# A change to a kernel

A Trainium2 kernel in raw Bass. Each change is traced through the code before it is run; then its result is given, and at the end why.

## The inputs

From the reference program:

~~~python
kernel_name = 'mk_cond_seq_d4_seqx_r4_70ffb0'
~~~

The reference program's inputs, by name, type and shape:

~~~text
x: float32 [8, 512, 256]
cond_1024: float32 [8, 256]
condB_cfgscale: float32 [8]
L0_cond_wi: float32 [256, 256]
L0_cond_ni: float32 [256]
L0_cond_wf: float32 [256, 256]
L0_cond_nf: float32 [256]
L0_cond_wg: float32 [256, 256]
L0_cond_ng: float32 [256]
L0_cond_wo: float32 [256, 256]
L0_cond_no_: float32 [256]
L0_cond_gn: float32 [256]
L0_cond_wm1: float32 [2048, 256]
L0_cond_nm1: float32 [256]
L0_cond_wm2: float32 [256, 1024]
L0_cond_nm2: float32 [1024]
L0_cond_wa0: float32 [256, 256]
L0_cond_na0: float32 [256]
L0_cond_wa1: float32 [1792, 256]
L0_cond_na1: float32 [256]
L0_cond_wa2: float32 [256, 896]
L0_cond_na2: float32 [896]
L0_cond_wa3: float32 [1536, 256]
L0_cond_ba3: float32 [1536]
L0_cond_na3: float32 [256]
L0_cond_wr: float32 [1536]
L0_cond_wa4: float32 [1536, 1536]
L0_cond_ba4: float32 [1536]
L0_cond_na4: float32 [1536]
L1_cond_norm_in_w: float32 [256]
L1_cond_pre_w: float32 [256, 256]
L1_cond_harm_w: float32 [256, 16]
L1_cond_harm_b: float32 [256]
L1_cond_style_w: float32 [256, 256]
L1_cond_merge_w: float32 [256, 512]
L1_cond_merge_b: float32 [256]
L1_cond_ffn_w1: float32 [1024, 256]
L1_cond_ffn_b1: float32 [1024]
L1_cond_ffn_w2: float32 [256, 1024]
L1_cond_ffn_b2: float32 [256]
L1_cond_norm_out_w: float32 [256]
L2_cond_norm1_g: float32 [256]
L2_cond_norm1_b: float32 [256]
L2_cond_Wq: float32 [256, 256]
L2_cond_Wk: float32 [256, 256]
L2_cond_Wv: float32 [256, 256]
L2_cond_Wo: float32 [256, 256]
L2_cond_norm2_g: float32 [256]
L2_cond_norm2_b: float32 [256]
L2_cond_W1: float32 [256, 1024]
L2_cond_W2: float32 [1024, 256]
L2_cond_ada_W: float32 [256, 1536]
L2_cond_ada_b: float32 [1536]
L3_cond_Wm: float32 [256, 1536]
L3_cond_bm: float32 [1536]
L3_cond_Lam_re: float32 [64]
L3_cond_Lam_im: float32 [64]
L3_cond_B_re: float32 [64, 256]
L3_cond_B_im: float32 [64, 256]
L3_cond_C_re: float32 [256, 64]
L3_cond_C_im: float32 [256, 64]
L3_cond_D_diag: float32 [256]
L3_cond_log_step: float32 [64]
L3_cond_Wc: float32 [256, 512]
L3_cond_bc: float32 [512]
L3_cond_W1: float32 [256, 1024]
L3_cond_b1: float32 [1024]
L3_cond_W2: float32 [1024, 256]
L3_cond_b2: float32 [256]
~~~

## The kernel

This version passes the check below. Parts that the changes do not touch are left out, as marked.

~~~python
from contextlib import ExitStack
import concourse.bass as bass
from concourse import mybir
P = 128
ALU = mybir.AluOpType
ACT = mybir.ActivationFunctionType
AX = mybir.AxisListType
F32 = mybir.dt.float32
BF16 = mybir.dt.bfloat16
B, L, D = 8, 512, 256
T = L // P
KD = D // P
FF = 4 * D
KF = FF // P
ADA_H = 64 * ((int(D * 4.0 * 2 / 3) + 255) // 64)
OUT6 = 6 * D
ROUND = 12582912.0
class Signal:
    def __init__(self, nc, name, per=T, step=1, primed=0):
        self.sem = nc.alloc_semaphore(name)
        self.per, self.step, self.primed = per, step, primed
    def at(self, b, n):
        return b * (self.per * self.step) + (n + self.primed) * self.step
class Chain:
    def __init__(self, eng, sem, b=0, per=0):
        self.eng, self.sem, self.b, self.per, self.n = eng, sem, b, per, 0
    def link(self, instruction):
        self.n += 1
        instruction.then_inc(self.sem, 1)
        self.eng.wait_ge(self.sem, self.b * self.per + self.n if self.per else self.n)
    def close(self):
        assert self.n == self.per, (self.n, self.per)
class Small:
    def __init__(self, tile):
        self.tile, self.used = tile, 0
    def __call__(self, *shape):
        n = 1
        for d in shape:
            n *= d
        part = self.tile[:, self.used:self.used + n]
        self.used += n
        assert self.used <= self.tile.shape[1], self.used
        if len(shape) == 2:
            part = part.rearrange("p (a b) -> p a b", a=shape[0])
        return part
def tok(t):
    return slice(t * P, (t + 1) * P)
def tile_of(b, t):
    return bass.ds(b * (T * D) + t * D, D)
def mm(nc, out, pairs, **kw):
    for i, (w, m) in enumerate(pairs):
        last = nc.tensor.matmul(out, w, m, start=(i == 0), stop=(i == len(pairs) - 1), **kw)
    return last
def turn(nc, out, in_, ident):
    return nc.tensor.matmul(out, in_, ident, is_transpose=True, start=True, stop=True)
def row_of(v):
    return v.rearrange("(a n) -> a n", a=1)
COND_W = [("wa0", KD, D), ("wa1", KD, 2 * ADA_H), ("wa2", ADA_H // P, D), ("wa3", KD, OUT6), ("wa4", OUT6 // P, OUT6)]
MAIN_W = [("wi", KD, D), ("wf", KD, D), ("wg", KD, D), ("wo", KD, D), ("wm1", KD, 2 * FF), ("wm2", KF, D)]
K6 = OUT6 // P
KA = ADA_H // P
PIECE = OUT6
LOAD4 = 2
COND_N = ("na0", "na1", "na2", "na3", "na4")
VECTORS = (("na0", KD), ("na1", KD), ("na2", KA), ("na3", KD), ("na4", K6), ("wr", K6), ("ba3", K6))
WM1 = len(COND_W) + 4
BY_DVE = (0, 1, 2, 3)
def pieces_of(i):
    _, k, n = (COND_W + MAIN_W)[i]
    return [(a, min(a + PIECE, k * n)) for a in range(0, k * n, PIECE)]
def piece_number(i, j):
    return sum(len(pieces_of(q)) for q in range(i)) + j
def sign_number(i, j):
    return sum(len(pieces_of(q)) for q in range(len(BY_DVE), i)) + j
def setup(nc, io, main, mean, ident, mod0, arena_a, arena_b, arena_c, x_res, x_loaded):
    groups = COND_W + MAIN_W
    with ExitStack() as ctx:
        def sb(name, shape, dt=F32):
            return ctx.enter_context(nc.sbuf_tensor("su_" + name, shape, dt))
        def ps(name, shape):
            return ctx.enter_context(nc.psum_tensor("su_" + name, shape, F32))
        def sem(name):
            return nc.alloc_semaphore("su_" + name)
        size = [k * n for _, k, n in groups]
        raw4, raw_main = sb("raw4", [P, size[4]]), arena_b
        first4, tern, at = arena_c[:, 0:PIECE].bitcast(BF16), [], size[2]
# ... lines 87 to 89 left out
        raw, at = {2: arena_a[:, 0:size[2]], 4: raw4[:]}, 0
# ... lines 91 to 93 left out
        at = 0
# ... lines 95 to 98 left out
        def codes(i, a, z):
            if i == 4:
                return first4[:, a:z] if a < 2 * PIECE else raw4[:, a - 2 * PIECE:a - PIECE].bitcast(BF16)[:, 0:PIECE]
            return (tern[i] if i < 4 else main[i - 5])[:, a:z]
# ... lines 103 to 116 left out
        def col(name):
            a = 0
            for other, k in VECTORS:
                if other == name:
                    return cols[:, a:a + k].rearrange("p (k a) -> p k a", a=1).to_broadcast([P, k, B])
                a += k
        def by_k(tile, k):
            return tile[:, 0:k * B].rearrange("p (k b) -> p k b", k=k)
        def over_k(tile, k):
            return tile[:, 0:k * B].rearrange("p (k b) -> p b k", k=k)
        def every(tile, k):
            return tile[:, 0:B].rearrange("p (a b) -> p a b", a=1).to_broadcast([P, k, B])
# ... lines 129 to 145 left out
        with nc.Block() as block:
            @block.sync
            def _(sp):
                def weight(i):
                    name, k, _ = groups[i]
                    sp.dma_start(raw[i].rearrange("p (k n) -> p k n", k=k), io["L0_cond_" + name].rearrange("(k p) n -> p k n", p=P)).then_inc(loaded[i], 16)
# ... lines 152 to 185 left out
                def absolute(i, first, end):
                    nonlocal done
                    if i != 4:
                        act.wait_ge(loaded[i], 16)
                    for j in range(first, end):
                        a, z = pieces_of(i)[j]
                        if i == 4 and j % LOAD4 == 0:
                            act.wait_ge(loaded4[j // LOAD4], 16)
                        if done:
                            act.wait_ge(abs_summed, done)
                        ac.activation(junk[:, 0:z - a], raw[i][:, a:z], ACT.Abs, accum_out=parts[:, i, j:j + 1]).then_inc(abs_summed, 1)
                        done += 1
                def sign(i):
                    for j, (a, z) in enumerate(pieces_of(i)):
                        act.wait_ge(rounded, piece_number(i, j) + 1)
                        if i == 4 and j >= 2:
                            act.wait_ge(signed, sign_number(i, j - 2) + 1)
                        ac.activation(codes(i, a, z), raw[i][:, a:z], ACT.Sign, bias=back[:]).then_inc(signed, 1)
# ... lines 204 to 222 left out
                def total(i, many=1):
                    if many == 1:
                        pe.wait_ge(asum_ready, i + 1 if i < 5 else i - 3)
                        source = asum[:, i:i + 1]
                    else:
                        pe.wait_ge(abs_summed, piece_number(5, 0) + many)
                        source = parts[:, i:i + many, 0]
                    if i:
                        pe.wait_ge(mean_ready, i if i <= 5 else i - 3)
                    nc.tensor.matmul(ps_total[:, i:i + many], ones[:], source, start=True, stop=True).then_inc(total_ready, 1)
                def squares(n):
                    pe.wait_ge(sqk_ready, n + 1)
                    nc.tensor.matmul(ps_sum[0:B, 0:1], sqk[:], ones[:, 0:1], start=True, stop=True).then_inc(summed, 1)
                def largest(i):
                    pe.wait_ge(pmax_ready, i + 1)
                    turn(nc, ps_max[0:B, 0:P], pmax[:], ident[:]).then_inc(max_turned, 1)
                def spread(n, many):
                    pe.wait_ge(diag_ready, n + 1)
                    nc.tensor.matmul(ps_all[:, 0:many * B], ones[0:B, :], diag[:, 0:many * B], start=True, stop=True).then_inc(all_ready, 1)
                def product(i):
                    k, n = groups[i][1], groups[i][2]
                    pe.wait_ge(q_ready, i + 1)
                    pe.wait_ge(clipped_ready, piece_number(i + 1, 0))
                    if i == 0:
                        pe.wait_ge(cols_ready, 1)
                    for c in range(n // P):
                        last = mm(nc, ps_t[:, c * B:(c + 1) * B], [(tern[i][:, m * n + c * P:m * n + (c + 1) * P], q[:, m * B:(m + 1) * B]) for m in range(k)])
                    last.then_inc(y_ready, 1)
# ... lines 251 to 294 left out
            def _(dve):
                V = nc.vector
# ... lines 297 to 309 left out
                def absolute(i, j):
                    a, z = pieces_of(i)[j]
                    if j == 0:
                        dve.wait_ge(loaded[i], 16)
                    V.tensor_reduce(parts[:, i, j:j + 1], raw[i][:, a:z], AX.X, ALU.add, apply_absolute_value=True).then_inc(abs_summed_v, 1)
                def whole(i, j):
                    a, z = pieces_of(i)[j]
                    V.tensor_scalar(raw[i][:, a:z], raw[i][:, a:z], inv[:, i:i + 1], ROUND, ALU.mult, ALU.add).then_inc(rounded, 1)
                def low(i, j):
                    a, z = pieces_of(i)[j]
                    dve.wait_ge(rounded, piece_number(i, j) + 1)
                    V.tensor_scalar(codes(i, a, z), raw[i][:, a:z], ROUND, 1.0, ALU.subtract, ALU.min).then_inc(lowered, 1)
                def clipped(i, j):
                    a, z = pieces_of(i)[j]
                    dve.wait_ge(lowered, piece_number(i, j) + 1)
                    V.tensor_scalar(codes(i, a, z), codes(i, a, z), -1.0, None, ALU.max).then_inc(clipped_ready, 1)
                def ternary(i, first, end):
                    for j in range(first, end):
                        whole(i, j)
                        if j > first:
                            clipped(i, j - 1)
                        low(i, j)
                    clipped(i, end - 1)
                def squared(k, n):
                    V.tensor_tensor(sq[:, 0:k * B], h[:, 0:k * B], h[:, 0:k * B], ALU.mult).then_inc(sq_ready, 1)
                    dve.wait_ge(sq_ready, n + 1)
                    V.tensor_reduce(sqk[:], over_k(sq, k), AX.X, ALU.add).then_inc(sqk_ready, 1)
                def mean_square(k, n, eps):
                    dve.wait_ge(summed, n + 1)
                    V.tensor_scalar(ms[:], ps_sum[0:B, 0:1], 1.0 / (k * P), eps, ALU.mult, ALU.add).then_inc(ms_ready, 1)
                def front(i, n):
                    k = width[i]
                    squared(k, n)
                    V.tensor_tensor(by_k(xn, k), by_k(h, k), col(COND_N[i]), ALU.mult).then_inc(xn_ready, 1)
                    mean_square(k, n, 1e-8)
                    dve.wait_ge(xn_ready, i + 1)
                    V.tensor_reduce(pmax[:], over_k(xn, k), AX.X, ALU.max, apply_absolute_value=True).then_inc(pmax_ready, 1)
                def peak(i):
                    dve.wait_ge(max_turned, i + 1)
                    V.tensor_reduce(top[:], ps_max[0:B, 0:P], AX.X, ALU.max).then_inc(top_ready, 1)
# ... lines 350 to 365 left out
                def quantised(i, n):
                    k = width[i]
                    step = Chain(dve, qv_step, i, 2)
                    dve.wait_ge(all_ready, n + 1)
                    step.link(V.tensor_tensor(by_k(qv, k), by_k(xn, k), every(ps_all, k), ALU.mult))
                    step.link(V.tensor_scalar(qv[:, 0:k * B], qv[:, 0:k * B], ROUND, None, ALU.add))
                    V.tensor_scalar(q[:, 0:k * B], qv[:, 0:k * B], ROUND, None, ALU.subtract).then_inc(q_ready, 1)
                    step.close()
                    if i < 4:
                        V.tensor_copy(out5[:], ps_all[:, B:2 * B]).then_inc(out5_ready, 1)
                def taken(i):
                    k = groups[i][2] // P
                    dve.wait_ge(out5_ready, i + 1)
                    dve.wait_ge(y_ready, i + 1)
                    V.tensor_tensor(by_k(h, k), by_k(ps_t, k), every(out5, k), ALU.mult).then_inc(h_ready, 1)
                    dve.wait_ge(h_ready, i + 1)
# ... lines 382 to 462 left out
POOL_TILES = (0, 2)
SP_TURN = (
    ("load_gate", 0, -108), ("load_norm", 0, -106), ("mods", 0, -108), ("load_style", 0, -110), ("load_mlp", 0, -108), ("mods", 1, -108))
POOL_TURN = (
# ... lines 467 to 471 left out
ACT_TURN = (
# ... lines 473 to 483 left out
PE_TURN = (
# ... lines 485 to 494 left out
DVE_TURN = (
# ... lines 496 to 506 left out
SP_BESIDE = ((("dup", 0, 0), ("dup", 1, 0)), (("nkeep", 0, 0), ("nkeep", 1, 0)))
POOL_BESIDE = {
# ... lines 509 to 512 left out
ACT_BESIDE = {
# ... lines 514 to 524 left out
PE_BESIDE = {
# ... lines 526 to 557 left out
DVE_BESIDE = {
# ... lines 559 to 571 left out
H_AT, XW_AT = 0, T * FF
ARENA_A = T * FF + T * 3 * D
S5_AT = 3 * KD * D + KD * D + KD * FF + KF * D + 2 * T * D // 16
GU_AT, XT_AT, HT_AT = 0, KF * L, KF * L + KD * L
Z_AT = HT_AT + KD * L
Z2_AT = Z_AT + KD * (L + 3)
G_AT = Z2_AT + KD * (L + 2)
ARENA_B = G_AT + KD * L
MX_AT, MX2_AT, TH_AT, SG_AT = 0, T * D, 2 * T * D, 3 * T * D
ARENA_C = 4 * T * D
NS = 64
TWO_PI = 6.283185307179586
TWO_PI_HI = 6.28125
DOUBLINGS = L.bit_length() - 1
W_IN_AT, W_OUT_AT, COS_AT, SIN_AT = 0, D, 2 * D, 2 * D + L
DECAY_AT = 2 * D + 2 * L
PREP3 = DECAY_AT + 2
B2_AT, B1_AT = DECAY_AT + 2, DECAY_AT + 2 + D
GATE_AT = KD * FF + KF * D
def view(arena, at, *shape):
    n = 1
    for d in shape:
        n *= d
    part = arena[:, at:at + n]
    if len(shape) == 2:
        return part.rearrange("p (a b) -> p a b", a=shape[0])
    if len(shape) == 3:
        return part.rearrange("p (a b c) -> p a b c", a=shape[0], b=shape[1])
    return part
def attention_weights(arena):
    at, out = 0, {}
    for name, k, n in (("qkv", KD, 3 * D), ("o", KD, D), ("1", KD, FF), ("2", KF, D), ("cos", T, D // 16), ("sin", T, D // 16)):
        out[name] = view(arena, at, k, n)
        at += k * n
    assert at <= ARENA_A
    return out
def steps(table):
    first, last = min(-a for _, _, a in table), B + max(-a for _, _, a in table)
    for b in range(first, last):
        for stage, n, ahead in table:
            if 0 <= b + ahead < B:
                yield stage, n, b + ahead
def layers01(nc, io, w, mean, ident, mod0, style1, mods, mod2, mod3, skip3, prep3, arena_a, arena_b, arena_c, x_res, x_loaded, psum, att):
    H2 = io["c_harmonics"].shape[0]
    with ExitStack() as ctx:
        def sb(name, shape, dt=F32):
            return ctx.enter_context(nc.sbuf_tensor("l0_" + name, shape, dt))
        def sem(name):
            return nc.alloc_semaphore("l0_" + name)
        def sig(name, per=T, step=1):
            return Signal(nc, "l0_" + name, per, step)
# ... lines 623 to 660 left out
        at = 2304 + 2 * KD * OUT6
# ... lines 662 to 703 left out
        base_ready, merged, merge_ready, ssq4_ready, rstd4_ready, yn_ready = (
            sig("base_ready"), sig("merged"), sig("merge_ready"), sig("ssq4_ready"), sig("rstd4_ready", 1), sig("yn_ready"))
        turned4, hT_ready, f1_ready, gu_ready, f2_ready, x3_ready = (
            sig("turned4", KD), sig("hT_ready", KD), sig("f1_ready", KF), sig("gu_ready", KF), sig("f2_ready"), sig("x3_ready"))
        dve_step, pool_step = sem("dve_step"), sem("pool_step")
        small_loaded, weights_loaded, harm_halved, harm_done, tanh_ready = (
# ... lines 710 to 719 left out
        def x_tile(e, t):
            return x_res[:, (e * T + t) * D:(e * T + t + 1) * D]
        def two_banks(a):
            return psum[:, a:a + 2, :].rearrange("p a b -> p (a b)")
        def o_bank(t):
            return (2, 1, 0, 2)[t]
        with nc.Block() as block:
# ... lines 727 to 819 left out
                def root(out, sums, scale, eps, source, signal):
                    step.link(gp.tensor_scalar(sums, source, scale, eps, ALU.mult, ALU.add))
                    gp.tensor_tensor(out, sums, half[:, 0:T], ALU.pow).then_inc(signal.sem, 1)
# ... lines 823 to 981 left out
            def _(act):
                ac = nc.scalar
                def squares(e, t, source, out, done, scratch):
                    if t:
                        act.wait_ge(done.sem, done.at(e, t))
                    ac.activation(scratch[:], source, ACT.Square, accum_out=out[:, t:t + 1]).then_inc(done.sem, 1)
                for stage, t, e in steps(ACT_TURN):
# ... lines 989 to 1107 left out
                    elif stage == "gelu":
                        act.wait_ge(f1_ready.sem, f1_ready.at(e, t + 1))
                        if e:
                            act.wait_ge(f2_ready.sem, f2_ready.at(e - 1, T))
                        ac.activation(gu[:, t, :], psum[:, 6 + t % 2, :], ACT.Gelu, bias=b_f1[:, t:t + 1]).then_inc(gu_ready.sem, 1)
                    att.act(act, ACT_BESIDE.get((stage, t, e), ()))
            @block.tensor
            def _(pe):
                for stage, t, e in steps(PE_TURN):
# ... lines 1117 to 1208 left out
                        if e:
                            continue
                        source, cond, width, at = (w_ada, cT, 6 * KD, 0) if t == 0 else (w_m, condT, 6 * KD, 6 * KD)
                        if t == 0:
                            pe.wait_ge(ada_loaded, 16 * 8)
                            pe.wait_ge(cT_ready, 1)
                            pe.wait_ge(tanh_ready, KD)
                        else:
                            pe.wait_ge(wm_loaded, 16 * 6)
                            pe.wait_ge(rows_ready, 1)
                        for j in range(width):
                            mm(nc, psum[:, 7, (at + j) * B:(at + j + 1) * B], [(source[:, k, tok(j)], cond[:, k, :]) for k in range(KD)])
                        for j in range(2 * KD if t else 0):
                            mm(nc, psum[:, 7, (at + width + j) * B:(at + width + j + 1) * B], [(w_c[:, k, tok(j)], cond[:, k, :]) for k in range(KD)])
                        for i in range(2):
                            last = mm(nc, psum[0:B, 6, i * D:(i + 1) * D], [(cond[:, k, :], source[:, k, (3 * i + 2) * D:(3 * i + 3) * D]) for k in range(KD)])
                        last.then_inc(mods_done, 1)
                    elif stage == "s5p":
                        if e < B - 1:
                            continue
                        pe.wait_ge(bb_ready, 2)
                        for k in range(KD):
                            last = turn(nc, psum[:, 2, tok(k)], bb[:, tok(k)], ident[:])
                        last.then_inc(bb_turned, 1)
                        turn(nc, psum[0:2 * KD * B, 2, tok(KD)], skip_cols.rearrange("p a b -> p (a b)"), ident[:]).then_inc(bb_turned, 1)
                    elif stage == "turn":
                        pe.wait_ge(xn_ready.sem, xn_ready.at(e, T))
                        if t:
                            pe.wait_ge(xT_ready.sem, xT_ready.at(e, t))
                        elif e:
                            pe.wait_ge(hT_ready.sem, hT_ready.at(e - 1, KD))
                        else:
                            pe.wait_ge(row_ready, 1)
                        for i in range(T):
                            last = turn(nc, psum[:, 3, tok(i)], xn[:, i, tok(t)], ident[:])
                        last.then_inc(turned3.sem, 1)
                    elif stage == "pre":
                        pe.wait_ge(xT_ready.sem, xT_ready.at(e, KD))
                        if t:
                            pe.wait_ge(zc_ready.sem, zc_ready.at(e, t))
                        elif e == 0:
                            pe.wait_ge(weights_scaled, 2)
                        mm(nc, psum[:, 3, :], [(w_pre[:, k, tok(t)], xT[:, k, :]) for k in range(KD)]).then_inc(z_ready.sem, 1)
                    elif stage == "dots":
                        pe.wait_ge(gsq_ready.sem, gsq_ready.at(e, KD))
                        for i in range(T):
                            mm(nc, psum[:, 3, i:i + 1], [(g[:, k, tok(i)], styleT[:, k, e:e + 1]) for k in range(KD)])
                        for i in range(T):
                            last = mm(nc, psum[:, 3, T + i:T + i + 1], [(gsq[:, k, tok(i)], one[:]) for k in range(KD)])
                        last.then_inc(dots_ready.sem, 1)
                    elif stage == "merge":
                        if t:
                            pe.wait_ge(merge_ready.sem, merge_ready.at(e, t))
                        else:
                            pe.wait_ge(dots_taken.sem, dots_taken.at(e, 1))
                        mm(nc, psum[:, 3, 0:D], [(xT[:, k, tok(t)], w_merge[:, k, :]) for k in range(KD)])
                        mm(nc, psum[:, 3, D:2 * D], [(g[:, k, tok(t)], w_merge[:, KD + k, :]) for k in range(KD)]).then_inc(merged.sem, 1)
                    elif stage == "turn2":
                        pe.wait_ge(yn_ready.sem, yn_ready.at(e, T))
                        if t:
                            pe.wait_ge(hT_ready.sem, hT_ready.at(e, t))
                        for i in range(T):
                            last = turn(nc, psum[:, 3, tok(i)], y[:, i, tok(t)], ident[:])
                        last.then_inc(turned4.sem, 1)
                    elif stage == "f1":
                        if t >= 2:
                            pe.wait_ge(gu_ready.sem, gu_ready.at(e, t - 1))
                        else:
                            pe.wait_ge(hT_ready.sem, hT_ready.at(e, KD))
                            if e:
                                pe.wait_ge(x3_ready.sem, x3_ready.at(e - 1, 3 + t))
                            else:
                                pe.wait_ge(weights_scaled, 2 * KD)
                                pe.wait_ge(rows_ready, 2)
                        mm(nc, psum[:, 6 + t % 2, :], [(w_f1[:, k, tok(t)], hT[:, k, :]) for k in range(KD)]).then_inc(f1_ready.sem, 1)
                    elif stage == "f2":
                        i = t // 2
                        if t == 0:
                            pe.wait_ge(gu_ready.sem, gu_ready.at(e, KF))
                        elif t % 2 == 0 and i >= 2:
                            pe.wait_ge(x3_ready.sem, x3_ready.at(e, i - 1))
                        for f in range(t % 2 * T, t % 2 * T + T):
                            last = pe.matmul(psum[:, 6 + i % 2, 0:D], gu[:, f, tok(i)], w_f2[:, f, :], start=(f == 0), stop=(f == KF - 1))
                        if t % 2:
                            last.then_inc(f2_ready.sem, 1)
                    if (stage, t, e) == ("pre", 1, B - 1):
                        pe.wait_ge(x2_ready.sem, x2_ready.at(e, T))
                        pe.wait_ge(front_loaded, 16 * 5)
                    att.pe(pe, PE_BESIDE.get((stage, t, e), ()))
            @block.vector
            def _(dve):
                V = nc.vector
                step = Chain(dve, dve_step)
                def scales(amax, root, deq, qs, weight_mean, done):
                    step.link(V.tensor_tensor(deq[:], amax[:], root[:], ALU.mult))
                    step.link(V.tensor_scalar(deq[:], deq[:], 1e-5, 1.0 / 127.0, ALU.max, ALU.mult))
                    step.link(V.reciprocal(qs[:], deq[:]))
                    V.tensor_scalar(deq[:], deq[:], weight_mean, None, ALU.mult)
                    V.tensor_tensor(qs[:], qs[:], root[:], ALU.mult).then_inc(done.sem, 1)
                dve.wait_ge(x_loaded, 16)
                step.link(V.tensor_scalar(mean["ifg"][:, :, 1], mean["ifg"][:, :, 1], 0.5, None, ALU.mult))
                for stage, t, e in steps(DVE_TURN):
                    if stage == "stats":
                        if e:
                            dve.wait_ge(rstd_ready.sem, rstd_ready.at(e - 1, 1))
                        if t == 0:
                            for i in range(T):
                                last = V.bn_stats(bn[:, i, :], x_tile(e, i))
                            last.then_inc(bn_ready.sem, 1)
                        else:
                            dve.wait_ge(bn_ready.sem, bn_ready.at(e, 1))
                            for i in range(T):
                                V.bn_aggr(mv[:, i, :], bn[:, i, :]).then_inc(stats.sem, 1)
                    elif stage == "xw":
                        if e == 0 and t == 0:
                            dve.wait_ge(ifg_loaded, 16 * 3)
                        dve.wait_ge(mx_ready.sem, mx_ready.at(e, t + 1))
                        if e:
                            dve.wait_ge(turned.sem, turned.at(e - 1, t + 1))
                        V.tensor_tensor(xw[:, t, :, :], mx[:, t:t + 1, :].to_broadcast([P, 3, D]), n_ifg[:], ALU.mult).then_inc(xw_ready.sem, 1)
                    elif stage == "amax":
                        dve.wait_ge(xw_ready.sem, xw_ready.at(e, t + 1))
                        if e:
                            dve.wait_ge(qs_ready.sem, qs_ready.at(e - 1, 1))
                        V.tensor_reduce(amax[:, t, :], xw[:, t, :, :], AX.X, ALU.max, apply_absolute_value=True).then_inc(amax_ready.sem, 1)
                    elif stage == "qs":
                        dve.wait_ge(amax_ready.sem, amax_ready.at(e, T))
                        dve.wait_ge(rms_ready.sem, rms_ready.at(e, 1))
                        roots = rms[:].rearrange("p (t a) -> p t a", a=1).to_broadcast([P, T, 3])
                        step.link(V.tensor_tensor(deq[:], amax[:], roots, ALU.mult))
                        step.link(V.tensor_scalar(deq[:], deq[:], 1e-5, 1.0 / 127.0, ALU.max, ALU.mult))
                        step.link(V.reciprocal(qs[e % 2][:], deq[:]))
                        V.tensor_tensor(deqw[e % 2][:], deq[:], mean["ifg"].to_broadcast([P, T, 3]), ALU.mult)
                        V.tensor_tensor(qs[e % 2][:], qs[e % 2][:], roots, ALU.mult).then_inc(qs_ready.sem, 1)
                    elif stage == "qT":
                        dve.wait_ge(turned.sem, turned.at(e, t + 1))
                        if e or t >= 2:
                            dve.wait_ge(y_ready.sem, y_ready.at(e, t - 1))
                        V.tensor_scalar(qT[:, t % 2, :, :].rearrange("p a n -> p (a n)"), two_banks(0)[:, 0:3 * D], ROUND, None,
                                        ALU.subtract).then_inc(qT_ready.sem, 1)
                    elif stage == "niv":
                        dve.wait_ge(th_ready.sem, th_ready.at(e, t + 1))
                        V.scalar_tensor_tensor(out=si[:, t, :], in0=th[:, t, :], scalar=1.0, in1=si[:, t, :],
                                               op0=ALU.subtract, op1=ALU.mult).then_inc(niv_ready.sem, 1)
                    elif stage == "scan":
                        dve.wait_ge(fi_ready.sem, fi_ready.at(e, T))
                        for k in range(KD):
                            last = V.tensor_tensor_scan(oT[:, k, :], fT[:, k, :], iT[:, k, :], 0.0, ALU.mult, ALU.add)
                        last.then_inc(scanned.sem, 1)
                    elif stage == "u":
                        dve.wait_ge(ssqo_ready.sem, ssqo_ready.at(e, t + 1))
                        dve.wait_ge(sgn_ready.sem, sgn_ready.at(e, t + 1))
                        V.tensor_tensor(u[:, t, :], psum[:, o_bank(t), 0:D], sg[:, t, :], ALU.mult).then_inc(u_ready.sem, 1)
                    elif stage == "amaxo":
                        dve.wait_ge(xo_ready.sem, xo_ready.at(e, T))
                        V.tensor_reduce(amaxo[:], xo[:], AX.X, ALU.max, apply_absolute_value=True).then_inc(amaxo_ready.sem, 1)
# ... lines 1365 to 1472 left out
                        def all_batches(a, k):
                            return a.rearrange("p (k a) -> p k a", a=1).to_broadcast([P, k, B])
# ... lines 1475 to 1561 left out
HEADS, HD = 16, D // 16
SROWS = 6 * HD
MROWS = 3
HGROUP = 4
NG = HEADS // HGROUP
UNITS = HEADS * T
BLOCK = 2 * HD
VSTEP = HD + 1
PRE = 3 * HD
Q_ROWS = ((0, 0, 48), (48, 16, 16), (64, 0, 32))
K_ROWS = ((0, 0, 32), (32, 16, 16), (48, 0, 48))
COPIES = 2 * (len(Q_ROWS) + len(K_ROWS))
TURN = (
# ... lines 1575 to 1600 left out
TAIL = (
# ... lines 1602 to 1606 left out
def attention_order(b):
    return [(stage, n, b + ahead) for stage, n, ahead in (TAIL if b == B else TURN) if 0 <= b + ahead < B]
class Attention:
    def __init__(self, rest, sync, pool, act, pe, dve, next_loads):
        self.rest, self.sync, self.pool, self.act, self.pe, self.dve, self.next_loads = rest, sync, pool, act, pe, dve, next_loads
FRONT_TILES = (
# ... lines 1613 to 1615 left out
FRONT_BYTES = 49888
def front_tiles(nc):
    with ExitStack() as ctx:
        return {name: ctx.enter_context(nc.sbuf_tensor("l2_" + name, list(shape), dt)) for name, shape, dt in FRONT_TILES}
def attention(nc, io, ident, nT, mods, mod2, mod3, prep3, arena_a, arena_b, arena_c, x_res, psum, front):
    def sem(name):
        return nc.alloc_semaphore("l2_" + name)
    def sig(name, per=T, step=1):
        return Signal(nc, "l2_" + name, per, step)
# ... lines 1625 to 1652 left out
    proj_ready = add1_ready = x1_ready = stats2 = rstd2_ready = xn2_ready = turned2 = hT_ready = None
    f1_ready = gu_ready = f2_ready = add2_ready = x_ready = None
    def rest(sb):
        nonlocal prob, gu, tokens, turned_over
        nonlocal gate_loaded, next_loaded, st_ready, exp_ready, pv_ready, ou_ready, ou_turned, on_ready, on_turned, onT_ready
        nonlocal proj_ready, add1_ready, x1_ready, stats2, rstd2_ready, xn2_ready, turned2, hT_ready
        nonlocal f1_ready, gu_ready, f2_ready, add2_ready, x_ready
        v.append(sb("v1", [P, T, VSTEP * HEADS + BLOCK - VSTEP]))
        prob = sb("prob", [P, 2, T, L])
# ... lines 1662 to 1669 left out
        stats2, rstd2_ready, xn2_ready, turned2, hT_ready = sig("stats2"), sig("rstd2_ready", 1), sig("xn2_ready"), sig("turned2", KD), sig("hT_ready", KD)
        f1_ready, gu_ready, f2_ready, add2_ready, x_ready = sig("f1_ready", KF), sig("gu_ready", KF), sig("f2_ready"), sig("add2_ready"), sig("x_ready")
    def bf(a):
        return psum[:, a, :].bitcast(BF16)
    def x_tile(e, t):
        return x_res[:, (e * T + t) * D:(e * T + t + 1) * D]
    def value_bank(g):
        return 5 if g == NG - 1 else 6
    def mlp_bank(e, t):
        return 5 + t % 2 if e == B - 1 else 5 if t < 2 else 1
    def turn_bank(e, n):
        return n + (6 if e else 4)
    def qk_bank(e):
        return 6 if e else 4
    def v_bank(e):
        return 7 if e else 5
    def max_bank(e, n):
        return 5 if e == 0 and n < 2 else 7
# ... lines 1688 to 1735 left out
    def act(act, items):
        for stage, n, e in items:
# ... lines 1738 to 1755 left out
            elif stage == "f1":
                act.wait_ge(f1_ready.sem, f1_ready.at(e, n + 1))
                act.activation(gu[:, n, :], psum[:, 5 + n % 2, :], ACT.Gelu).then_inc(gu_ready.sem, 1)
            elif stage == "turn":
                act.wait_ge(turned.sem, turned.at(e, n + 1))
# ... lines 1761 to 1768 left out
                values = v[e % 2][:, n, 0:HEADS * VSTEP].rearrange("p (h c) -> p h c", c=VSTEP)[:, :, 0:HD]
                act.activation(values, psum[:, v_bank(e), 0:D].rearrange("p (h d) -> p h d", h=HEADS), ACT.Copy).then_inc(v_ready.sem, 1)
            elif stage in ("qturn", "kturn"):
                i = 0 if stage == "qturn" else 1
                if n == 0 and e:
                    act.wait_ge(dup_loaded.sem, dup_loaded.at(e, 0))
                act.wait_ge(qk_turned.sem, qk_turned.at(e, 2 * n + i + 1))
                act.activation(early[0:2 * PRE, i, :, tok(n)], bf(0)[0:2 * PRE, :].rearrange("p (h n) -> p h n", h=8),
                               ACT.Copy).then_inc(early_ready.sem, 1)
    def pe(pe, items):
        for stage, n, e in items:
            if stage == "st":
                s, j = n // HGROUP, n % HGROUP
                if e < 2 and n == 0:
                    pe.wait_ge(ones_ready, e + 1)
                if s % T == 0 and j == 0:
                    pe.wait_ge(nm_loaded.sem, nm_loaded.at(e, MROWS * (s // T + 1)))
                if n >= 2 or e:
                    pe.wait_ge(exp_ready.sem, exp_ready.at(e, n - 1))
                head = s // T * HGROUP + j
                pe.matmul(psum[:, 2 + n % 2, :], kT[e % 2][:, head, tok(s % T)], qT[e % 2][:, head, :], start=True, stop=True).then_inc(st_ready.sem, 1)
            elif stage == "pv":
                g, kt = n // T, n % T
                pe.wait_ge(exp_ready.sem, exp_ready.at(e, HGROUP * (n + 1)))
                if kt == 0 and (g or e):
                    pe.wait_ge(ou_ready.sem, ou_ready.at(e, g))
                for j in range(HGROUP):
                    at = (g * HGROUP + j) * VSTEP
                    last = pe.matmul(psum[j * BLOCK:(j + 1) * BLOCK, 4, :], v[e % 2][:, kt, at:at + BLOCK], prob[:, n % 2, j, :],
                                     start=(kt == 0), stop=(kt == T - 1), tile_position=(0, j * BLOCK))
                last.then_inc(pv_ready.sem, 1)
            elif stage == "outurn":
                pe.wait_ge(ou_ready.sem, ou_ready.at(e, n + 1))
                if n == 0 and e:
                    pe.wait_ge(gu_ready.sem, gu_ready.at(e - 1, KF))
                elif n == 0:
                    pe.wait_ge(r_ready.sem, r_ready.at(e + 1, T))
                elif n == NG - 1 and e:
                    pe.wait_ge(add2_ready.sem, add2_ready.at(e - 1, 2))
                elif n == 1:
                    pe.wait_ge(on_ready.sem, on_ready.at(e, 1))
                elif n == 2:
                    pe.wait_ge(onT_ready.sem, onT_ready.at(e, 1))
                for t in range(T):
                    last = turn(nc, psum[:, value_bank(n), tok(t)], ou[:, tok(t)], ident[:])
                last.then_inc(ou_turned.sem, 1)
            elif stage == "onturn":
                pe.wait_ge(on_ready.sem, on_ready.at(e, 2 * (n + 1)))
                for t in range(T):
                    last = turn(nc, psum[:, 6 - n, tok(t)], tokens[:, t, tok(n)], ident[:])
                last.then_inc(on_turned.sem, 1)
            elif stage == "proj":
                if n == 0:
                    pe.wait_ge(onT_ready.sem, onT_ready.at(e, KD))
                elif n == 2:
                    pe.wait_ge(add1_ready.sem, add1_ready.at(e, 1))
                mm(nc, psum[:, 5, n % 2 * D:(n % 2 + 1) * D], [(turned_over[:, k, tok(n)], w_o[:, k, :]) for k in range(KD)]).then_inc(proj_ready.sem, 1)
            elif stage == "turn2":
                if n == 0:
                    pe.wait_ge(xn2_ready.sem, xn2_ready.at(e, T))
                else:
                    pe.wait_ge(hT_ready.sem, hT_ready.at(e, n))
                for t in range(T):
                    last = turn(nc, psum[:, 5, tok(t)], tokens[:, t, tok(n)], ident[:])
                last.then_inc(turned2.sem, 1)
            elif stage == "f1":
                if n == 0:
                    pe.wait_ge(hT_ready.sem, hT_ready.at(e, KD))
                elif n == 1:
                    if e + 2 < B:
                        pe.wait_ge(r_ready.sem, r_ready.at(e + 2, T))
                    pe.wait_ge(on_ready.sem, on_ready.at(e, NG))
                else:
                    pe.wait_ge(gu_ready.sem, gu_ready.at(e, n - 1))
                mm(nc, psum[:, 5 + n % 2, :], [(w_1[:, k, tok(n)], turned_over[:, k, :]) for k in range(KD)]).then_inc(f1_ready.sem, 1)
            elif stage == "f2":
                t, q = n // 4, n % 4
                if n == 0:
                    pe.wait_ge(gu_ready.sem, gu_ready.at(e, KF))
                elif q == 0 and e == B - 1:
                    pe.wait_ge(add2_ready.sem, add2_ready.at(e, t - 1))
                elif q == 0 and t == 2:
                    pe.wait_ge(max_ready.sem, max_ready.at(min(e + 2, B - 1), 48 if e + 2 < B else UNITS))
                elif q == 0:
                    pe.wait_ge(add2_ready.sem, add2_ready.at(e, t))
                for f in (2 * q, 2 * q + 1):
                    last = pe.matmul(psum[:, mlp_bank(e, t), 0:D], gu[:, f, tok(t)], w_2[:, f, :], start=(f == 0), stop=(f == KF - 1))
                if q == 3:
                    last.then_inc(f2_ready.sem, 1)
            elif stage == "turn":
                if n == 0:
                    pe.wait_ge(xn_ready.sem, xn_ready.at(e, T))
                    if e >= 2:
                        pe.wait_ge(on_ready.sem, on_ready.at(e - 2, NG - 1))
                elif e:
                    pe.wait_ge(nT_ready.sem, nT_ready.at(e - 1, NG - 2))
                for t in range(T):
                    last = turn(nc, psum[:, turn_bank(e, n), tok(t)], xn[:, t, tok(n)], ident[:])
                last.then_inc(turned.sem, 1)
            elif stage == "qkv":
                if n == 0:
                    pe.wait_ge(xT_ready.sem, xT_ready.at(e, KD))
                    if e:
                        pe.wait_ge(nT_ready.sem, nT_ready.at(e - 1, NG - 1))
                else:
                    pe.wait_ge(r_ready.sem, r_ready.at(e, n))
                    pe.wait_ge(v_ready.sem, v_ready.at(e, n))
                mm(nc, psum[:, qk_bank(e), :], [(xT[:, k, tok(n)], w_qkv[:, k, 0:2 * D]) for k in range(KD)])
                mm(nc, psum[:, v_bank(e), 0:D], [(xT[:, k, tok(n)], w_qkv[:, k, 2 * D:3 * D]) for k in range(KD)]).then_inc(qkv_ready.sem, 1)
            elif stage in ("qturn", "kturn"):
                i = 0 if stage == "qturn" else 1
                if i:
                    pe.wait_ge(early_ready.sem, early_ready.at(e, 2 * n + 1))
                else:
                    pe.wait_ge(parts_ready.sem, parts_ready.at(e, n + 1))
                    if n:
                        pe.wait_ge(early_ready.sem, early_ready.at(e, 2 * n))
                    elif e:
                        pe.wait_ge(max_ready.sem, max_ready.at(e - 1, 48))
                    else:
                        pe.wait_ge(identb_ready, 1)
                for h in range(HEADS // 2):
                    last = turn(nc, bf(0)[0:2 * PRE, tok(h)], part[:, i, 2 * h:2 * h + 2, :, :].rearrange("p h a d -> p (h a d)"), identb[:])
                last.then_inc(qk_turned.sem, 1)
            elif stage == "s":
                if n == 0:
                    pe.wait_ge(dup_loaded.sem, dup_loaded.at(e, 2 * COPIES))
                    if e:
                        pe.wait_ge(max_ready.sem, max_ready.at(e - 1, UNITS))
                elif n == 48:
                    pe.wait_ge(early_ready.sem, early_ready.at(min(e + 1, B - 1), 2 * T))
                    if e >= 2:
                        pe.wait_ge(add2_ready.sem, add2_ready.at(e - 2, T))
                if n >= 2:
                    pe.wait_ge(max_ready.sem, max_ready.at(e, n - 1))
                pe.matmul(psum[:, n % 2, :], qT[e % 2][0:SROWS, n // T, tok(n % T)], kT[e % 2][0:SROWS, n // T, :],
                          start=True, stop=True).then_inc(s_ready.sem, 1)
            elif stage == "nturn":
                pe.wait_ge(npart_ready.sem, npart_ready.at(e, n + 1))
                if n or e:
                    pe.wait_ge(nT_ready.sem, nT_ready.at(e, n))
                front = e + 1 if n == NG - 1 else e
                pe.wait_ge(v_ready.sem, v_ready.at(min(front, B - 1), T))
                if n == 2 and e + 1 < B:
                    pe.wait_ge(xT_ready.sem, xT_ready.at(e + 1, KD))
                for t in range(T):
                    last = turn(nc, bf(max_bank(e, n))[0:MROWS * HGROUP, 512 + t * P:512 + (t + 1) * P], npart[:, t, :, :].rearrange("p a h -> p (a h)"), identb[:])
                last.then_inc(n_turned.sem, 1)
    def dve(dve, items):
        def norm(e, bn, moments, counted, before=None):
            for t in range(T):
                if before is not None:
                    dve.wait_ge(before.sem, before.at(e, t + 1))
                last = dve.bn_stats(bn[:, t, :], x_tile(e, t))
            dve_chain.link(last)
            for t in range(T):
                dve.bn_aggr(moments[:, t, :], bn[:, t, :]).then_inc(counted.sem, 1)
        def normed(e, dst, moments, root, ready, done):
            dve.wait_ge(ready.sem, ready.at(e, 1))
            for t in range(T):
                dve.tensor_scalar(dst[:, t, :], x_tile(e, t), moments[:, t, 0:1], root[:, t:t + 1], ALU.subtract, ALU.mult).then_inc(done.sem, 1)
# ... lines 1930 to 2019 left out
def layer2(nc, att):
    def turns():
        for b in range(B + 1):
            yield from attention_order(b)
    with ExitStack() as ctx:
        def sb(name, shape, dt=F32):
            return ctx.enter_context(nc.sbuf_tensor("l2_" + name, shape, dt))
# ... lines 2027 to 2030 left out
            def _(sp):
                att.sync(sp, turns())
                att.next_loads(sp)
            @block.gpsimd
            def _(pool):
                att.pool(pool, (("ones", 0, 1), *turns()))
            @block.scalar
            def _(act):
                att.act(act, turns())
            @block.tensor
            def _(pe):
                att.pe(pe, turns())
            @block.vector
            def _(dve):
                att.dve(dve, turns())
# ... lines 2046 to 2056 left out
def layer3(nc, ident, mods, skip3, arena_b, arena_c, x_res, out, psum):
    with ExitStack() as ctx:
        def sb(name, shape, dt=F32):
            return ctx.enter_context(nc.sbuf_tensor("l3_" + name, shape, dt))
        def sem(name):
            return nc.alloc_semaphore("l3_" + name)
        def sig(name, per=T, step=1):
            return Signal(nc, "l3_" + name, per, step)
# ... lines 2065 to 2082 left out
        stats2, rstd2_ready, xn2_ready, turned2, hT_ready = sig("stats2"), sig("rstd2_ready", 1), sig("xn2_ready"), sig("turned2", KD), sig("hT_ready", KD)
        f1_ready, gu_ready, f2_ready, add2_ready, y_ready, stored = (
            sig("f1_ready", KF), sig("gu_ready", KF), sig("f2_ready"), sig("add2_ready"), sig("y_ready"), sig("stored", 1, 16))
        dve_step, pool_step = sem("dve_step"), sem("pool_step")
        def x_tile(e, t):
            return x_res[:, (e * T + t) * D:(e * T + t + 1) * D]
        def x_batch(e):
            return x_res[:, e * T * D:(e + 1) * T * D].rearrange("p (t d) -> p t d", t=T)
        def skip_row(e, i):
            return skip[:, e, i:i + 1, :].to_broadcast([P, T, D])
        def s5_bank(pair):
            return 7 - pair
        with nc.Block() as block:
            @block.sync
            def _(sp):
                rows = skip3.rearrange("(a i k b) n -> a b i k n", a=1, i=2, k=KD)
                for first, end, loaded in ((0, 1, skip_loaded[0]), (1, B, skip_loaded[1])):
                    for e in range(first, end):
                        for i in range(2):
                            sp.dma_start(skip[:, e, i, :].rearrange("p (k n) -> p k n", k=KD), rows[:, e, i, :, :].to_broadcast([P, KD, P])).then_inc(loaded, 16)
                for b in range(0, B):
                    sp.wait_ge(y_ready.sem, y_ready.at(b, T))
                    sp.dma_start(out[b:b + 1, :, :].rearrange("b (t p) d -> p (b t) d", p=P),
                                 x_res[:].rearrange("p (n d) -> p n d", d=D)[:, b * T:(b + 1) * T, :]).then_inc(stored.sem, 16)
                sp.wait_ge(stored.sem, stored.at(B, 0))
# ... lines 2108 to 2134 left out
            def _(act):
                for stage, n, e in steps(ACT_TURN3):
# ... lines 2137 to 2150 left out
                    elif stage == "f1":
                        act.wait_ge(f1_ready.sem, f1_ready.at(e, n + 1))
                        if e:
                            act.wait_ge(f2_ready.sem, f2_ready.at(e - 1, T))
                        act.activation(gu[:, n, :], psum[:, n % 2, :], ACT.Gelu_apprx_tanh, bias=b_1[:, n:n + 1]).then_inc(gu_ready.sem, 1)
            @block.tensor
            def _(pe):
                for stage, n, e in steps(PE_TURN3):
# ... lines 2159 to 2187 left out
                    elif stage == "f1":
                        if n == 0:
                            pe.wait_ge(hT_ready.sem, hT_ready.at(e, KD))
                        if n >= 2:
                            pe.wait_ge(gu_ready.sem, gu_ready.at(e, n - 1))
                        mm(nc, psum[:, n % 2, :], [(w_1[:, k, tok(n)], hT[:, k, :]) for k in range(KD)]).then_inc(f1_ready.sem, 1)
                    elif stage == "f2":
# ... lines 2195 to 2198 left out
                        for f in range(KF):
                            if n == 0:
                                pe.wait_ge(gu_ready.sem, gu_ready.at(e, f + 1))
                            last = pe.matmul(psum[:, 2 + n % 2, 0:D], gu[:, f, tok(n)], w_2[:, f, :], start=(f == 0), stop=(f == KF - 1))
                        last.then_inc(f2_ready.sem, 1)
# ... lines 2204 to 2254 left out
def build(nc, io, out):
    with ExitStack() as ctx:
        def sb(name, shape, dt=F32):
            return ctx.enter_context(nc.sbuf_tensor("k_" + name, shape, dt))
# ... lines 2259 to 2263 left out
        mod2 = nc.dram_tensor("mod2", (B, 2 * D), F32, kind="Internal").ap()
        mod3 = nc.dram_tensor("mod3", (B, 2 * D), F32, kind="Internal").ap()
        prep3 = nc.dram_tensor("prep3", (P, PREP3), F32, kind="Internal").ap()
        skip3 = nc.dram_tensor("skip3", (2 * KD * B, P), F32, kind="Internal").ap()
        front = front_tiles(nc)
        start = nc.snapshot_sems()
        with ExitStack() as l0:
            def sb0(name, shape, dt=F32):
                return l0.enter_context(nc.sbuf_tensor("k_" + name, shape, dt))
# ... lines 2273 to 2275 left out
            x_loaded = nc.alloc_semaphore("x_loaded")
            before = nc.snapshot_sems()
            mod0 = nc.dram_tensor("mod0", (B, OUT6), F32, kind="Internal").ap()
# ... lines 2279 to 2286 left out
            style1 = nc.dram_tensor("style1", (B, D), F32, kind="Internal").ap()
            psum = ctx.enter_context(nc.psum_tensor("k_psum", [P, 8, 512], F32))
# ... lines 2289 to 2295 left out
def reset_semaphores(nc, start):
    nc.clear_and_free_semaphores(nc.allocated_since(start))
    nc.all_engine_barrier()
TURNED = ("L0_cond_wi", "L0_cond_wf", "L0_cond_wg", "L0_cond_wo", "L0_cond_wm1", "L0_cond_wm2", "L0_cond_wa0", "L0_cond_wa1", "L0_cond_wa2",
          "L0_cond_wa3", "L0_cond_wa4", "L1_cond_pre_w", "L1_cond_harm_w", "L1_cond_style_w", "L1_cond_merge_w", "L1_cond_ffn_w1",
          "L1_cond_ffn_w2", "L3_cond_C_re", "L3_cond_C_im")
COLUMNS = ("L1_cond_harm_b", "L1_cond_norm_in_w", "L1_cond_norm_out_w", "L1_cond_ffn_b1", "L2_cond_norm1_g", "L2_cond_norm1_b",
           "L2_cond_norm2_g", "L2_cond_norm2_b", "L2_cond_ada_b", "L3_cond_bm", "L3_cond_bc", "L3_cond_b1", "L3_cond_D_diag")
def shape_constants():
    import numpy as np
    pos = (np.arange(L) / max(1, L - 1)).astype(np.float32)
    ang = (2.0 * np.pi * pos[:, None].astype(np.float64) * np.arange(1, 9)[None, :])
    harmonics = np.stack([np.sin(ang), np.cos(ang)], axis=-1).reshape(L, 16).T
    inv_freq = (1.0 / 10000.0 ** (np.arange(0, 16, 2, dtype=np.float32) / 16)).astype(np.float32)
    freqs = (np.arange(L, dtype=np.float32)[:, None] * inv_freq[None, :]).astype(np.float64)
    cos = np.concatenate([np.cos(freqs), np.cos(freqs)], -1)
    sin = np.concatenate([-np.sin(freqs), np.sin(freqs)], -1)
    spread = np.zeros((P, P), np.float32)
    spread[(np.arange(P) // BLOCK) * BLOCK + HD, np.arange(P)] = 1.0
    return {"c_spread": spread, "c_harmonics": np.ascontiguousarray(harmonics, np.float32), "c_cos": cos.astype(np.float32), "c_sin": sin.astype(np.float32)}
def arrays_of(inputs):
    import numpy as np
    arrays = {}
    for name, a in inputs.items():
        a = np.asarray(a)
        arrays[name] = np.ascontiguousarray(a.T if name in TURNED else a)
        if name in COLUMNS:
            arrays[name + "_col"] = np.ascontiguousarray(a.reshape(-1, P).T)
    arrays["condT"] = np.ascontiguousarray(np.asarray(inputs["cond_1024"]).T)
    arrays.update(shape_constants())
    return arrays
def kernel(**inputs):
    import numpy as np
    from concourse import bacc
    from concourse.bass_utils import run_bass_kernel_spmd
    nc = bacc.Bacc("TRN2", target_bir_lowering=False, num_devices=1)
    arrays = arrays_of(inputs)
    io = {name: nc.dram_tensor("in_" + name, a.shape, mybir.dt.from_np(a.dtype), kind="ExternalInput").ap() for name, a in arrays.items()}
    out = nc.dram_tensor("out", (B, L, D), F32, kind="ExternalOutput").ap()
    build(nc, io, out)
    r = run_bass_kernel_spmd(nc, [{"in_" + name: a for name, a in arrays.items()}], core_ids=[0])
    return r.results[0]["out"]
~~~

## The check

Each version is built for the chip and then run in the instruction-level simulator with its race detector on. The run must end, and the outputs must be finite and agree with the reference within bounds. A version can fail by a data race, a semaphore race, a deadlock, NaN or inf, wrong values, a read of memory that it has not written, or a refusal by the build. The simulator fills memory that was never written with NaN and refuses most reads of bytes that still belong to an earlier tile.

## Change 1, to the kernel above

~~~diff
--- before.py
+++ after.py
@@ -1283,8 +1283,8 @@
                         mm(nc, psum[:, 6 + t % 2, :], [(w_f1[:, k, tok(t)], hT[:, k, :]) for k in range(KD)]).then_inc(f1_ready.sem, 1)
                     elif stage == "f2":
                         i = t // 2
-                        if t == 0:
-                            pe.wait_ge(gu_ready.sem, gu_ready.at(e, KF))
+                        if t < 2:
+                            pe.wait_ge(gu_ready.sem, gu_ready.at(e, T * (t + 1)))
                         elif t % 2 == 0 and i >= 2:
                             pe.wait_ge(x3_ready.sem, x3_ready.at(e, i - 1))
                         for f in range(t % 2 * T, t % 2 * T + T):
@@ -1843,8 +1843,8 @@
                 mm(nc, psum[:, 5 + n % 2, :], [(w_1[:, k, tok(n)], turned_over[:, k, :]) for k in range(KD)]).then_inc(f1_ready.sem, 1)
             elif stage == "f2":
                 t, q = n // 4, n % 4
-                if n == 0:
-                    pe.wait_ge(gu_ready.sem, gu_ready.at(e, KF))
+                if n < 4:
+                    pe.wait_ge(gu_ready.sem, gu_ready.at(e, 2 * (n + 1)))
                 elif q == 0 and e == B - 1:
                     pe.wait_ge(add2_ready.sem, add2_ready.at(e, t - 1))
                 elif q == 0 and t == 2:
~~~

### Trace

1. The diff has two hunks.
   - Layer 1, PE stage "f2": the wait on `gu_ready` at t = 0 for KF becomes, for t < 2, a wait for T * (t + 1). It touches `gu_ready`, `gu` and PSUM bank 6.
   - Attention, PE stage "f2": the wait at n = 0 for KF becomes, for n < 4, a wait for 2 * (n + 1). It touches that layer's `gu_ready`, `gu` and bank 5.

2. Constants: D = 256, FF = 1024, KF = 8, T = 4, KD = 2. Both `gu_ready` signals are `sig("gu_ready", KF)`, so `at(e, n)` is 8e + n, and 8e + n means that gelus 0 to n-1 of batch e are complete.

3. Does the data in `gu` arrive in time in layer 1? The loop is `for f in range(t % 2 * T, t % 2 * T + T)`. At t = 0 it reads f = 0..3 and the wait is 8e + 4. At t = 1 it reads f = 4..7 and the wait is 8e + 8. Later t follow on the same queue. The operand reads are covered.

4. Does it in attention? q = n for n < 4, and `for f in (2 * q, 2 * q + 1)` reads f = 0,1 after 8e + 2, then 2,3 after +4, 4,5 after +6 and 6,7 after +8. These reads are covered too.

5. Does either new condition swallow an older branch? In layer 1, t = 1 met neither old branch, since `t % 2 == 0` is false. In attention, n = 1, 2, 3 have q != 0, so no old branch applied. No wait of another branch is lost, and the thresholds rise in order, so no new cycle arises from them: each is at most the old count.

6. What else did the full count KF protect? In layer 1, f1 writes `psum[:, 6 + t % 2, :]`, and the gelu reads `psum[:, 6 + t % 2, :]`. The f2 product writes `psum[:, 6 + i % 2, 0:D]`, with i = 0 at t = 0, hence bank 6. Gelus 0, 2, 4 and 6 read bank 6. The old wait 8e + 8 put all of them before f2's first write.

7. Where does f2 t = 0 stand on PE? PE_TURN is left out. In the passing code it waits for gelu 7, which needs `f1_ready.at(e, 8)`, so f1 t = 7 must be earlier on PE; otherwise that code would hang. This order is unchanged.

8. Does f1's own chain close the gap? For t >= 2, f1 waits `gu_ready.at(e, t - 1)`. At t = 6 that is 8e + 5, and at t = 7 it is 8e + 6: gelus 0..5 are done. Gelu 6 raises the count to 8e + 7, which neither f1 nor the new wait of 8e + 4 requires. So f2 t = 0 can write bank 6, columns 0..255, while ScalarE's gelu 6 reads all 512 columns of that bank. PE program order covers f1 t = 6 against f2, but not the reader on ScalarE.

9. Would the wait at t = 1 help? It asks for 8e + 8, but it comes after the four t = 0 matmuls, the first with `start=(f == 0)`, have already gone to bank 6. It comes too late for them. The Trainium skill's PSUM page says a TensorE write and a ScalarE access in one bank and quadrant at once is a collision that the hardware does not arbitrate.

10. Attention, same question: f1 writes bank `5 + n % 2`, and its gelu reads the same; f1 n = 7 waits 8e + 6. `mlp_bank(e, 0)` is 5 for e < B - 1, and 5 + 0 = 5 at e = B - 1. Gelu 6 reads bank 5. f2 n = 0 now waits only 8e + 2, so no wait of the f1/f2 path orders its write to `psum[:, 5, 0:D]` after gelu 6 either. Bank 6 is not the target here, so gelu 7 is clear.

11. Could another PE wait lie between? The turn and beside tables are left out, and a stage between f1 t = 7 and f2 could wait for a later ScalarE result. No printed line of the f1/f2 path does so.

12. Forecast: the operand counts are exact, but the bank's reader lost its order. Layer 1 meets it first, for batch 0: f2's write in bank 6 against gelu 6's read, an access pair that no printed wait orders. Finite wrong values could follow, yet the race detector should report the pair first. The remaining doubt is an unseen wait between the stages.

Verdict before the run: it fails with a data race (chance of passing: 10 in 100).

### Result

The version failed with a data race.

~~~text
PsumBankConflict: PSUM bank conflict (core 0): PE WRITE(k_psum) and the earlier Activation READ(k_psum) both use PSUM bank 6, partitions 0-31, and nothing orders them: the earlier instruction is Activation instruction #968 and engine PE is only synchronized with Activation instructions through #967.
Prior Instruction I-4572 : ACT Activation wait:S[l0_f2_ready]>=28 out=[dt.float32@k_arena_b_set+3072:[[9226, 128], [1, 512]]] in=[dt.float32@k_psum_set+3072:[[4096, 128], [1, 512]], dt.float32@l0_small_set+287:[[400, 128], [1, 1]], 1, 0] func=ActivationFunctionType.Gelu  update:S[l0_gu_ready]++1
Current Instruction I-8144 :  PE Matmult wait:S[l0_gu_ready]>=60 out=[dt.float32@k_psum_set+3072:[[4096, 128], [1, 256]]] in=[dt.float32@l0_w_f2_set:[[2048, 128], [1, 256]], dt.float32@k_arena_b_set:[[9226, 128], [1, 128]]] start_tensor_calc=True stop_tensor_calc=False tile_size=(128, 128) tile_position=(0, 0) 
~~~

## Trying a fix

Step 8 found this: 60 is `gu_ready.at(7, 4)`, and #968 is gelu 6 of batch 7, reading bank 6 (offset 3072). PE knows only #967. The batch is 7, not step 12's 0. The first f2 product must wait for seven gelus, as must step 10's bank 5 twin.

~~~diff
--- before.py
+++ after.py
@@ -1285,5 +1285,5 @@
                         i = t // 2
                         if t < 2:
-                            pe.wait_ge(gu_ready.sem, gu_ready.at(e, T * (t + 1)))
+                            pe.wait_ge(gu_ready.sem, gu_ready.at(e, KF - 1 + t))
                         elif t % 2 == 0 and i >= 2:
                             pe.wait_ge(x3_ready.sem, x3_ready.at(e, i - 1))
@@ -1845,5 +1845,5 @@
                 t, q = n // 4, n % 4
                 if n < 4:
-                    pe.wait_ge(gu_ready.sem, gu_ready.at(e, 2 * (n + 1)))
+                    pe.wait_ge(gu_ready.sem, gu_ready.at(e, max(KF - 1, 2 * (n + 1))))
                 elif q == 0 and e == B - 1:
                     pe.wait_ge(add2_ready.sem, add2_ready.at(e, t - 1))
~~~

Counts 8e + 7 put gelu 6 before the first write to its bank. Gelu 7 reads bank 7 in layer 1 and bank 6 in attention, neither written by f2 before the wait for 8e + 8. No count exceeds the original one, so no new deadlock should arise. The remaining risk is a stage in the left-out tables, between the first f2 parts, that relied on gelu 7 being complete. That seems small. Chance of passing: 87 in 100.

The patched version passed the check.

The run confirms that 8e + 7 before the first write and 8e + 8 before gelu 7's result is read satisfy the check; it was not run on a chip. The patch cures the fault in layer 1. In both layers f1's last part stands earlier on PE and waits for 8e + 6, so change 1 could free only gelus 6 and 7 to run beside f2; the patch takes back gelu 6 and keeps gelu 7 free. The attention hunk was not tested alone.

## Why change 1 failed

The message and the Trainium skill's PSUM page give the rule: a TensorE write and a ScalarE read in one bank and quadrant need an order, whichever columns they touch. Before the change the wait for KF at the first f2 product supplied it for every gelu of the batch.

The same overlap on hardware could give wrong results: colliding reads mostly return wrong data, and f2 also overwrites columns the gelu may still need.

The trace in hindsight. Steps 8 and 9 decided it and hold.

One step is false. Step 12 says "Layer 1 meets it first, for batch 0"; layer 1 is right, but the reported wait and the reader's wait both give batch 7. The printed lines do not show why batches 0 to 6 were not reported.

Step 11's doubt is settled for batch 7: no unseen wait orders the pair. PE_TURN and the beside tables stay unseen.

Step 10's fault in attention was never reported by a run, as layer 1 stopped the check first. It is inferred from the printed stage code: the stage tables are left out, so a wait in a stage between f1 and f2 is not excluded there. The patched version does not have it, since n = 0 there waits for 8e + 7.

To carry over. When a wait on a producer count is split to match the operands each matmul reads, also check whether the old full count ordered the last reader of the PSUM bank that the first matmul overwrites.
